# Reordering of weight splits, token mixes and factor stacking across the engines in the seven-product FFN steps

A Trainium2 kernel in raw Bass, reviewed for correctness before it was run.

## The reference

~~~python
import numpy as np
import jax
import jax.numpy as jnp
def _softmax(x, axis=-1):
    return jax.nn.softmax(x, axis=axis)
def _gelu(x):
    return jax.nn.gelu(x, approximate=True)
def _silu(x):
    return jax.nn.silu(x)
def _sigmoid(x):
    return jax.nn.sigmoid(x)
def _layernorm(x, axis=-1, eps=1e-05):
    m = jnp.mean(x, axis=axis, keepdims=True)
    v = jnp.var(x, axis=axis, keepdims=True)
    return (x - m) / jnp.sqrt(v + eps)
def _scatter_add(tgt, idx, src, axis=0):
    return tgt.at[idx].add(src)
def _segment_sum(src, seg, n):
    return jax.ops.segment_sum(src, seg, n)
kernel_name = 'mk_macaron_d1_jaxref_r8_652b7c'
def setup_inputs(seed: int=0):
    np.random.seed(seed)
    _w = jnp.asarray
    def _L0_attn_setup():
        import jax, jax.numpy as jnp
        import numpy as np
        import math
        B, S, DM = (1, 256, 512)
        H, HKV, HD = (32, 8, 128)
        EPS = 1e-06
        NEG_INF = -1e+30
        def _alibi_slopes(n_heads: int) -> np.ndarray:
            start = 2 ** (-2 ** (-(math.log2(n_heads) - 3)))
            return np.array([start * start ** i for i in range(n_heads)], dtype=np.float32)
        def _rmsnorm(t, w):
            tf = t.astype(jnp.float32)
            inv = jax.lax.rsqrt(jnp.mean(tf * tf, axis=-1, keepdims=True) + EPS)
            return (tf * inv * w).astype(t.dtype)
        key = jax.random.key(seed)
        ks = jax.random.split(key, 5)
        std = 0.02
        return {'x': jax.random.normal(ks[0], (B, S, DM), dtype=jnp.float32), 'Wq': jax.random.normal(ks[1], (H * HD, DM), dtype=jnp.float32) * std, 'Wk': jax.random.normal(ks[2], (HKV * HD, DM), dtype=jnp.float32) * std, 'Wv': jax.random.normal(ks[3], (HKV * HD, DM), dtype=jnp.float32) * std, 'Wo': jax.random.normal(ks[4], (H * HD, DM), dtype=jnp.float32).T * (std / math.sqrt(2 * 32)), 'q_norm_w': jnp.ones((HD,), dtype=jnp.float32), 'k_norm_w': jnp.ones((HD,), dtype=jnp.float32)}
    _L0_attn_in = _L0_attn_setup()
    def _L0_ffn_setup():
        import jax, jax.numpy as jnp
        import numpy as np
        B, S, H, I, R = (4, 32, 512, 1792, 4)
        def _anemll_linear(x, w, su, sv):
            w_eff = w * (su @ sv)
            return jnp.einsum('bsh,oh->bso', x, w_eff)
        key = jax.random.key(seed)
        ks = jax.random.split(key, 10)
        sd = 0.02
        return {'x': jax.random.normal(ks[0], (B, S, H), dtype=jnp.float32), 'gate_w': jax.random.normal(ks[1], (I, H), dtype=jnp.float32) * sd, 'gate_su': jax.random.normal(ks[2], (I, R), dtype=jnp.float32) * 0.5, 'gate_sv': jax.random.normal(ks[3], (R, H), dtype=jnp.float32) * 0.5, 'up_w': jax.random.normal(ks[4], (I, H), dtype=jnp.float32) * sd, 'up_su': jax.random.normal(ks[5], (I, R), dtype=jnp.float32) * 0.5, 'up_sv': jax.random.normal(ks[6], (R, H), dtype=jnp.float32) * 0.5, 'down_w': jax.random.normal(ks[7], (H, I), dtype=jnp.float32) * sd, 'down_su': jax.random.normal(ks[8], (H, R), dtype=jnp.float32) * 0.5, 'down_sv': jax.random.normal(ks[9], (R, I), dtype=jnp.float32) * 0.5}
    _L0_ffn_in = _L0_ffn_setup()
    _d = {'L0_attn_x': _L0_attn_in['x'], 'L0_attn_Wq': _L0_attn_in['Wq'], 'L0_attn_Wk': _L0_attn_in['Wk'], 'L0_attn_Wv': _L0_attn_in['Wv'], 'L0_attn_Wo': _L0_attn_in['Wo'], 'L0_attn_q_norm_w': _L0_attn_in['q_norm_w'], 'L0_attn_k_norm_w': _L0_attn_in['k_norm_w'], 'L0_ffn_gate_w': _L0_ffn_in['gate_w'], 'L0_ffn_gate_su': _L0_ffn_in['gate_su'], 'L0_ffn_gate_sv': _L0_ffn_in['gate_sv'], 'L0_ffn_up_w': _L0_ffn_in['up_w'], 'L0_ffn_up_su': _L0_ffn_in['up_su'], 'L0_ffn_up_sv': _L0_ffn_in['up_sv'], 'L0_ffn_down_w': _L0_ffn_in['down_w'], 'L0_ffn_down_su': _L0_ffn_in['down_su'], 'L0_ffn_down_sv': _L0_ffn_in['down_sv']}
    _x0 = _d['L0_attn_x']
    _d['L0_attn_x'] = jax.random.normal(jax.random.fold_in(jax.random.key(seed), 1), (2, 512, 512), dtype=_x0.dtype)
    del _x0
    return _d
def reference(L0_attn_x, L0_attn_Wq, L0_attn_Wk, L0_attn_Wv, L0_attn_Wo, L0_attn_q_norm_w, L0_attn_k_norm_w, L0_ffn_gate_w, L0_ffn_gate_su, L0_ffn_gate_sv, L0_ffn_up_w, L0_ffn_up_su, L0_ffn_up_sv, L0_ffn_down_w, L0_ffn_down_su, L0_ffn_down_sv):
    def _L0_attn_ref(x, Wq, Wk, Wv, Wo, q_norm_w, k_norm_w):
        import jax, jax.numpy as jnp
        import numpy as np
        import math
        B, S, DM = (1, 256, 512)
        H, HKV, HD = (32, 8, 128)
        EPS = 1e-06
        NEG_INF = -1e+30
        def _alibi_slopes(n_heads: int) -> np.ndarray:
            start = 2 ** (-2 ** (-(math.log2(n_heads) - 3)))
            return np.array([start * start ** i for i in range(n_heads)], dtype=np.float32)
        def _rmsnorm(t, w):
            tf = t.astype(jnp.float32)
            inv = jax.lax.rsqrt(jnp.mean(tf * tf, axis=-1, keepdims=True) + EPS)
            return (tf * inv * w).astype(t.dtype)
        b, s, _ = x.shape
        G = H // HKV
        q = (x @ Wq.T).reshape(b, s, H, HD).transpose(0, 2, 1, 3)
        k = (x @ Wk.T).reshape(b, s, HKV, HD).transpose(0, 2, 1, 3)
        v = (x @ Wv.T).reshape(b, s, HKV, HD).transpose(0, 2, 1, 3)
        q = _rmsnorm(q, q_norm_w)
        k = _rmsnorm(k, k_norm_w)
        qg = q.reshape(b, HKV, G, s, HD)
        scores = jnp.einsum('bkgqd,bksd->bkgqs', qg, k) / math.sqrt(HD)
        slopes = jnp.asarray(_alibi_slopes(H)).reshape(HKV, G)
        pos = jnp.arange(s, dtype=jnp.float32)
        rel = pos[None, :] - pos[:, None]
        bias = jnp.where(rel > 0, NEG_INF, slopes[:, :, None, None] * rel)
        attn = jax.nn.softmax(scores + bias[None], axis=-1)
        out = jnp.einsum('bkgqs,bksd->bkgqd', attn, v)
        out = out.reshape(b, H, s, HD).transpose(0, 2, 1, 3).reshape(b, s, H * HD)
        return out @ Wo.T
    def _L0_ffn_ref(x, gate_w, gate_su, gate_sv, up_w, up_su, up_sv, down_w, down_su, down_sv):
        import jax, jax.numpy as jnp
        import numpy as np
        B, S, H, I, R = (4, 32, 512, 1792, 4)
        def _anemll_linear(x, w, su, sv):
            w_eff = w * (su @ sv)
            return jnp.einsum('bsh,oh->bso', x, w_eff)
        a = _anemll_linear(x, gate_w, gate_su, gate_sv)
        b = _anemll_linear(x, up_w, up_su, up_sv)
        d = jax.nn.silu(a) * b
        return _anemll_linear(d, down_w, down_su, down_sv)
    x = L0_attn_x
    x = x + 0.5 * _L0_ffn_ref(_layernorm(x, axis=-1), L0_ffn_gate_w, L0_ffn_gate_su, L0_ffn_gate_sv, L0_ffn_up_w, L0_ffn_up_su, L0_ffn_up_sv, L0_ffn_down_w, L0_ffn_down_su, L0_ffn_down_sv)
    x = x + _L0_attn_ref(_layernorm(x, axis=-1), L0_attn_Wq, L0_attn_Wk, L0_attn_Wv, L0_attn_Wo, L0_attn_q_norm_w, L0_attn_k_norm_w)
    x = x + 0.5 * _L0_ffn_ref(_layernorm(x, axis=-1), L0_ffn_gate_w, L0_ffn_gate_su, L0_ffn_gate_sv, L0_ffn_up_w, L0_ffn_up_su, L0_ffn_up_sv, L0_ffn_down_w, L0_ffn_down_su, L0_ffn_down_sv)
    return x
_drawn_inputs = setup_inputs
def setup_inputs(seed=0):
    import zlib
    import numpy as np
    out = dict(_drawn_inputs(seed))
    spreads = {'L0_attn_q_norm_w': (1.0, 0.2), 'L0_attn_k_norm_w': (1.0, 0.2)}
    factors = {}
    for name, (base, spread) in spreads.items():
        noise = np.random.default_rng([zlib.crc32(name.encode()), seed]).standard_normal(out[name].shape)
        drawn = base * np.exp(spread * noise) if base else spread * noise
        out[name] = jnp.asarray(drawn.astype(out[name].dtype))
    for name, factor in factors.items():
        out[name] = (out[name] * factor).astype(out[name].dtype)
    return out
~~~

## The kernel before

This version passed the check below.

Parts that the change does not touch are left out, as marked.

~~~python
import itertools
from collections import namedtuple
from contextlib import ExitStack
import numpy as np
import concourse.bass as bass
from concourse import mybir
F32, F32R, I32 = mybir.dt.float32, mybir.dt.float32r, mybir.dt.int32
ALU = mybir.AluOpType
ACT = mybir.ActivationFunctionType
AX = mybir.AxisListType
P = 128
BANKS = 8
B, S, DM = 2, 512, 512
KC = DM // P
TB = S // P
H, HKV, HD = 32, 8, 128
G = H // HKV
QW = G * HD
QKW = QW + HD
QKVW = QKW + HD
FI = 1792
R = 4
CH = 2
STACK = 2 * 4 * R
STEPS = FI // P // CH
KINDS = ("gu0", "gu1", "down")
NK = len(KINDS)
LN_EPS, RMS_EPS = 1e-5, 1e-6
MASKED = -1e30
NEWTONS = 3
ROOT_MAGIC = 1597463007.0
SLOPE0 = 2 ** -(2 ** -(np.log2(H) - 3))
assert abs(SLOPE0 ** G - 0.5) < 1e-12
COLS = dict(gu0=2 * DM, gu1=2 * DM, down=CH * DM)
START = dict(gu0=0, gu1=2 * DM, down=4 * DM)
FFN_W = 4 * DM + CH * DM
BLOCK = 2 * 2 * P
assert FFN_W == KC * QKVW and G * DM <= FFN_W
SEVEN = {1: ("a11", "b11", "y"), 2: ("a12", "b21", "x"), 6: ("s2", "t2", "y"), 5: ("s1", "t1", "z"),
         7: ("s3", "t3", "y"), 4: ("a22", "t4", "y"), 3: ("s4", "b22", "z")}
Y_BANKS, Z_BANKS = range(0, 2), range(2, 4)
PLAIN = (0, STEPS - 1), (0,)
A = ("a11", "a12", "a21", "a22")
MIXES = ("t1", "t2", "t3", "t4")
GATED = ((0, 0), (1, 1), (1, 0), (0, 1))
UNITS = HKV * B * TB
LEAD = 4
CHUNKS = KC + 2
AHEAD = CHUNKS - KC
Result = namedtuple("Result", "bank nth")
def build(nc, scaled, x, ffn_w, ffn_fac, ffn_fix, factor_lo, w_qkv, w_o, norm_w, out):
# ... lines 52 to 54 left out
    with ExitStack() as ctx:
        def sb(name, shape, dt=F32, stack=ctx):
            return stack.enter_context(nc.sbuf_tensor(name, [P, *shape], dt))
        def semaphore(name):
            return ctx.enter_context(nc.semaphore(name))
        full = [semaphore(f"full{i}") for i in range(BANKS)]
        evac = [semaphore(f"evac{i}") for i in range(BANKS)]
        banks = [ctx.enter_context(nc.psum_tensor(f"bank{i}", [P, 512], F32)) for i in range(BANKS)]
        x_in = [semaphore(f"x_in{t}") for t in range(B * TB)]
        fix_in, norm_in, x_out = semaphore("fix_in"), semaphore("norm_in"), semaphore("x_out")
        w_in = {k: semaphore(f"w_in_{k}") for k in (*KINDS, "qkv", "o")}
        w_out = {k: semaphore(f"w_out_{k}") for k in KINDS}
        fac_in = {k: semaphore(f"fac_in_{k}") for k in KINDS}
        fix_hi, fac_hi, ffn_hi, qkv_hi, o_hi = (semaphore(f"{n}_hi") for n in ("fix", "fac", "ffn", "qkv", "o"))
        xn_hi, d_hi_done, kT_hi_done, qT_hi_done, probT_hi_done, oT_hi_done = (
            semaphore(f"{n}_hi_done") for n in ("xn", "d", "kT", "qT", "probT", "oT"))
        rows_copied, v_hi_done, exp_done, prob_done = (semaphore(n) for n in ("rows_copied", "v_hi_done", "exp_done", "prob_done"))
        fix_lo, fac_lo, ffn_lo, qkv_lo, o_lo = (semaphore(f"{n}_lo") for n in ("fix", "fac", "ffn", "qkv", "o"))
        xn_pool_done = semaphore("xn_pool_done")
        squares_done, rows_normed, bias_done, q_scale_done, ident_done, zeroed = (
            semaphore(n) for n in ("squares_done", "rows_normed", "bias_done", "q_scale_done", "ident_done", "zeroed"))
        weights_mixed, whole_done = semaphore("weights_mixed"), semaphore("whole_done")
        mix_done, mix_hi_done, mix_lo_done, silu_done, product_done = (
            semaphore(n) for n in ("mix_done", "mix_hi_done", "mix_lo_done", "silu_done", "product_done"))
        xn_done, d_done, sums_done, root_done, ln_root_done, inverse_done, own = (
            semaphore(n) for n in ("xn_done", "d_done", "sums_done", "root_done", "ln_root_done", "inverse_done", "own"))
# ... lines 81 to 86 left out
        ROOTS = 2 * (G + 1)
# ... lines 88 to 96 left out
        LEFT, RIGHT = lo_rows[:, 0:1], lo_rows[:, 1:2]
# ... lines 98 to 143 left out
        def unit(n):
            g, bi = divmod(n, B * TB)
            return g, *divmod(bi, TB)
        def seven(p, s):
            return s not in PLAIN[p]
        def gate_nth(p, s, c, b):
            return (p * STEPS + s) * CH * B + (GATED.index((c, b)) if seven(p, s) else b * CH + c)
        SCALES = [(0, kind) for kind in KINDS] + [(1, kind) for kind in KINDS] + [(2, "gu0"), (2, "gu1")]
        for s in range(2, STEPS - 1):
            SCALES += [(s + 1, "gu0"), (s + 1, "gu1"), (s, "down")]
        SCALES.append((STEPS - 1, "down"))
        SPLITS = []
        for p in range(2):
            SPLITS += [(p, 0, block) for block in (*A, "d0", "d1")] + [(p, 1, "a11"), (p, 1, "a12")]
            for s in range(1, STEPS):
                downs = [(p, s, "d0"), (p, s, "d1")]
                if not seven(p, s):
                    SPLITS += downs
                    continue
                SPLITS += [(p, s, block) for block in ("a22", "s2", "s1", "s3", "s4")]
                after = [(p, s + 1, "a11"), (p, s + 1, "a12")] if s + 1 < STEPS else []
                SPLITS += downs + after if s == 1 else after + downs
                if after and not seven(p, s + 1):
                    SPLITS += [(p, s + 1, "a21"), (p, s + 1, "a22")]
        def split_nth(p, s, block):
            return SPLITS.index((p, s, block))
        def kind_of(block):
            return "down" if block[0] == "d" else "gu0" if block in ("a11", "a12") else "gu1"
        def place(p, block):
            raw, h, l = room[p]
            mixed, mixed_h, mixed_l, _ = more[p]
            if block[0] in "ad":
                at = ("a11", "a12", "a21", "a22", "d0", "d1").index(block)
                return tuple(t[:, at * BLOCK:(at + 1) * BLOCK] for t in (raw, h, l))
            m = int(block[1]) - 1
            if block == "s3":
                return mixed[:, m, :], *place(p, "a21")[1:]
            at = ("s1", "s2", "s4").index(block)
            return mixed[:, m, :], mixed_h[:, at, :], mixed_l[:, at, :]
        def sevens(p, s):
            return sum(seven(*at) for at in itertools.product(range(2), range(STEPS)) if at <= (p, s))
        def xn_nth(L, b, t):
            return (L * B + b) * TB + t
        XN_DVE = [(L, b, t) for L, b in ((0, 0), (0, 1), (1, 0), (1, 1), (2, 1)) for t in range(TB)]
        XN_POOL = [(2, 0, t) for t in range(TB)]
        LN_ORDER = [(0, 0, 0), (0, 1, 0), (1, 0, 0), (1, 1, 0), (2, 0, 0), (2, 1, 0)]
        MIX_ORDER = (0, 2, 1, 3)
# ... lines 191 to 197 left out
        def tensor_program():
            made, taken, rotation = [0] * BANKS, [0] * BANKS, [range(BANKS)]
            def result(*key, bank=None):
# ... lines 201 to 207 left out
                return r, banks[r.bank]
            def matmul3(bank, left, right, first, last, more=False):
                (lh, ll), (rh, rl) = left, right
                pe.matmul(bank, lh, rh, start=first, stop=False, skip_group_check=more)
                pe.matmul(bank, lh, rl, start=False, stop=False, skip_group_check=more)
                return pe.matmul(bank, ll, rh, start=False, stop=last, skip_group_check=more)
            def scale_weights(s, kind):
                pe.wait_ge(fac_lo, SCALES.index((s, kind)) + 1)
                if s == 0:
                    pe.wait_ge(fix_lo, 2 if kind == "down" else 1)
                for half in range(2):
                    r, bank = result("scale", s, kind, half)
# ... lines 220 to 252 left out
            def down(p, s, b, blocks=range(TB)):
                _, w_h, w_l = room[p]
                _, _, d_hi, d_lo = gated[p]
                pe.wait_ge(ffn_lo, split_nth(p, s, "d1") + 1)
                pe.wait_ge(d_done, max(gate_nth(p, s, c, b) for c in range(CH)) + 1)
                for t in blocks:
# ... lines 259 to 266 left out
            def product(p, s, m):
                block, tokens, sum_in = SEVEN[m]
                _, w_h, w_l = place(p, block)
                pe.wait_ge(ffn_lo, split_nth(p, s, block) + 1)
                if tokens in MIXES:
                    at = MIXES.index(tokens)
# ... lines 273 to 453 left out
        def scalar_program():
            def load_first():
# ... lines 456 to 458 left out
                act.dma_start(fac_raw["gu0"], ffn_fac[0, 0]).then_inc(fac_in["gu0"], 16)
            def stack_factors(s, kind):
                act.wait_ge(fac_in[kind], 16 * (s + 1))
                if s:
                    r = results["scale", s - 1, kind, 1]
                    act.wait_ge(full[r.bank], r.nth)
                act.activation(fac[kind], fac_raw[kind], ACT.Copy, scale=LEFT if kind == "down" else RIGHT).then_inc(fac_hi, 1)
            def split(p, s, *blocks):
                for block in blocks:
                    raw, h, _ = place(p, block)
                    kind = kind_of(block)
                    if block[0] == "s":
                        act.wait_ge(weights_mixed, 4 * sevens(p, s) - 4 + int(block[1]))
                    elif p == 0:
                        r = results["scale", s, kind, (0 if block in ("a11", "a21", "d0") else 1)]
# ... lines 474 to 509 left out
            def silu_of(p, s, c, b):
                silu, _, _, _ = gated[p]
                at = GATED.index((c, b))
                if (c, b) == (1, 0):
                    r = results["product", p, s, 4, 0]
                    act.wait_ge(full[r.bank], r.nth)
                    act.activation(silu[:, at % 2, :], banks[r.bank][:, :], ACT.Silu).then_inc(evac[r.bank], 1)
                else:
                    r = results["product", p, s, {0: 2, 1: 5, 3: 3}[at], 0]
                    act.wait_ge(evac[r.bank], r.nth)
                    act.activation(silu[:, at % 2, :], silu[:, at % 2, :], ACT.Silu).then_inc(silu_done, 1)
            def product_hi(p, s, c, b):
                _, d, d_hi, _ = gated[p]
                at = GATED.index((c, b))
                if (c, b) == (1, 0):
                    r = results["product", p, s, 4, 1]
                    act.wait_ge(evac[r.bank], r.nth)
                else:
                    act.wait_ge(product_done, 3 * sevens(p, s) - 2 + min(at, 2))
                act.copy(d_hi[:, c, b, :], d[:, at % 2, :]).then_inc(d_hi_done, 1)
            def mix_hi(p, *ats):
                for at in ats:
                    act.wait_ge(mix_done, p * len(MIXES) + MIX_ORDER.index(at) + 1)
                    act.copy(mixes[p][0][:, at, :, :], mixed_tokens(at)).then_inc(mix_hi_done, 1)
            def ffn_first(p):
                gate_up(p, 0, 0, 0)
                gate_up(p, 0, 1, 0)
                turn_normed(2 * p, 1)
                if p == 0:
                    for kind in KINDS:
                        stack_factors(1, kind)
                gate_up(p, 0, 0, 1)
                split(p, 1, "a11", "a12")
                gate_up(p, 0, 1, 1)
                mix_hi(p, 0, 1)
            def ffn_second(p):
                partial_sum(p, 1, 1, 0)
                partial_sum(p, 1, 1, 1)
                split(p, 1, "a22", "s2")
                silu_of(p, 1, 0, 0)
                product_hi(p, 1, 0, 0)
                split(p, 1, "s1")
                mix_hi(p, 2, 3)
                split(p, 1, "s3", "s4", "d0", "d1")
                if p == 0:
                    stack_factors(2, "gu0")
                    stack_factors(2, "gu1")
                partial_sum(p, 1, 6, 0)
                partial_sum(p, 1, 6, 1)
                partial_sum(p, 1, 7, 0)
                silu_of(p, 1, 1, 1)
                partial_sum(p, 1, 7, 1)
                silu_of(p, 1, 1, 0)
                product_hi(p, 1, 1, 1)
                split(p, 2, "a11")
                product_hi(p, 1, 1, 0)
                split(p, 2, "a12")
            def ffn_step(p, s):
                after = s + 1 < STEPS
                silu_of(p, s - 1, 0, 1)
                partial_sum(p, s, 1, 0)
                product_hi(p, s - 1, 0, 1)
                partial_sum(p, s, 1, 1)
                split(p, s, "a22", "s2", "s1", "s3", "s4")
                if p == 0:
                    stack_factors(s + 1, "gu0")
                if after:
                    split(p, s + 1, "a11")
                silu_of(p, s, 0, 0)
                if after:
                    split(p, s + 1, "a12")
                if p == 0:
                    stack_factors(s + 1, "gu1")
                partial_sum(p, s, 6, 0)
                product_hi(p, s, 0, 0)
                partial_sum(p, s, 6, 1)
                if p == 0:
                    stack_factors(s, "down")
                split(p, s, "d0", "d1")
                partial_sum(p, s, 7, 0)
                silu_of(p, s, 1, 1)
                partial_sum(p, s, 7, 1)
                silu_of(p, s, 1, 0)
                product_hi(p, s, 1, 1)
                product_hi(p, s, 1, 0)
                if after and not seven(p, s + 1):
                    split(p, s + 1, "a21", "a22")
            def ffn_last(p):
                if p == 0:
                    silu_of(p, STEPS - 2, 0, 1)
                    product_hi(p, STEPS - 2, 0, 1)
                    stack_factors(STEPS - 1, "down")
                    gate_up(p, STEPS - 1, 0, 0)
                    split(p, STEPS - 1, "d0", "d1")
                    split_qkv(0, range(KC))
                    gate_up(p, STEPS - 1, 1, 0)
                    gate_up(p, STEPS - 1, 0, 1)
                    gate_up(p, STEPS - 1, 1, 1)
                else:
                    silu_of(p, STEPS - 1, 0, 1)
                    product_hi(p, STEPS - 1, 0, 1)
            def from_ffn_to_attention():
                turn_normed(1, 0)
                for n in range(LEAD):
# ... lines 614 to 619 left out
            def split_qkv(g, chunks):
                act.wait_ge(w_in["qkv"], 16 * (g + 1))
                for k in chunks:
                    if g * KC + k >= CHUNKS:
                        r = results["kv", (g - 1 if k >= AHEAD else g - 2) * B * TB + B * TB - 1]
                        act.wait_ge(full[r.bank], r.nth)
                    act.copy(qkv_h[(g * KC + k) % CHUNKS], qkv_raw[:, k, :]).then_inc(qkv_hi, 1)
# ... lines 627 to 731 left out
        def vector_program():
# ... lines 733 to 766 left out
            def normalize(L, b, blocks=range(TB)):
                dve.wait_ge(ln_root_done, LN_ORDER.index((L, b, blocks[0])) + 1)
                for t in blocks:
# ... lines 770 to 772 left out
                    dve.tensor_scalar(xn[:, t, :], xr[:, b * TB + t, :], mv[:, b * TB + t, 0:1], ln_root[:, t:t + 1],
                                      ALU.subtract, ALU.mult).then_inc(xn_done, 1)
            def scale_weights(s, kind):
                raw = early_room[0]
# ... lines 777 to 782 left out
            def turn_normed(L, b, blocks=range(TB)):
                for t in blocks:
# ... lines 785 to 787 left out
                    dve.tensor_tensor(xnT_lo[:, :, cols], banks[r.bank][:, :].rearrange("p (k c) -> p k c", k=KC),
                                      xnT_hi[:, :, cols].bitcast(F32), ALU.subtract).then_inc(evac[r.bank], 1)
            def gate_up(p, s, c, b):
                silu, d, d_hi, d_lo = gated[p]
# ... lines 792 to 795 left out
                dve.wait_ge(d_hi_done, gate_nth(p, s, c, b) + 1)
                dve.tensor_tensor(d_lo[:, c, b, :], d[:, c, :], d_hi[:, c, b, :].bitcast(F32), ALU.subtract).then_inc(d_done, 1)
            def down(p, s, b, blocks=range(TB)):
                for t in blocks:
                    r = results["down", p, s, b, t]
                    row = xr[:, b * TB + t, :]
                    dve.wait_ge(full[r.bank], r.nth)
                    dve.scalar_tensor_tensor(row, banks[r.bank][:, :], 0.5, row, ALU.mult, ALU.add).then_inc(evac[r.bank], 1)
                    if p == 0 and s == STEPS - 1:
                        dve.wait_ge(evac[r.bank], r.nth)
                        statistics(b * TB + t)
            def add_up(p, s, c, b, half):
                silu, d, _, _ = gated[p]
                at = GATED.index((c, b))
# ... lines 810 to 816 left out
                dve.tensor_tensor((d if half else silu)[:, at % 2, :], banks[r.bank][:, :],
                                  more[p][3][:, (1, 6, 7).index(before), half, :], ALU.add).then_inc(evac[r.bank], 1)
            def gated_product(p, s, c, b):
                silu, d, _, _ = gated[p]
                at = GATED.index((c, b))
                if (c, b) == (1, 0):
# ... lines 823 to 826 left out
                    dve.tensor_tensor(d[:, at % 2, :], banks[up.bank][:, :], silu[:, at % 2, :], ALU.mult).then_inc(evac[up.bank], 1)
                else:
                    up = results["product", p, s, {0: 2, 1: 5, 3: 3}[at], 1]
                    dve.wait_ge(evac[up.bank], up.nth)
                    dve.wait_ge(silu_done, 3 * sevens(p, s) - 2 + min(at, 2))
                    dve.tensor_tensor(d[:, at % 2, :], d[:, at % 2, :], silu[:, at % 2, :], ALU.mult).then_inc(product_done, 1)
            def product_lo(p, s, c, b):
                _, d, d_hi, d_lo = gated[p]
                at = GATED.index((c, b))
                dve.wait_ge(d_hi_done, gate_nth(p, s, c, b) + 1)
                dve.tensor_tensor(d_lo[:, c, b, :], d[:, at % 2, :], d_hi[:, c, b, :].bitcast(F32), ALU.subtract).then_inc(d_done, 1)
            def added_product(p, s, c, b):
                add_up(p, s, c, b, 0)
                add_up(p, s, c, b, 1)
                gated_product(p, s, c, b)
            def mix_tokens(p, *ats):
                b11, b21, b12, b22 = (whole[b][:, k:k + 2, :] for b, k in ((0, 0), (0, 2), (1, 0), (1, 2)))
                for at in ats:
# ... lines 845 to 851 left out
                    left, right = ((b12, b11), (b22, b11), (b22, b12), (b21, b22))[at]
                    dve.tensor_tensor(mixed_tokens(at), left, right, ALU.subtract).then_inc(mix_done, 1)
            def mix_lo(p, *ats):
                for at in ats:
                    t_h, t_l = (t[:, at, :, :] for t in mixes[p])
                    dve.wait_ge(mix_hi_done, p * len(MIXES) + at + 1)
                    dve.tensor_tensor(t_l, mixed_tokens(at), t_h.bitcast(F32), ALU.subtract).then_inc(mix_lo_done, 1)
            def ffn_first(p):
                if p == 0:
                    normalize(0, 1)
                gate_up(p, 0, 0, 0)
                if p == 1:
                    normalize(2, 1)
                gate_up(p, 0, 1, 0)
                turn_normed(2 * p, 1)
                down(p, 0, 0)
                mix_tokens(p, 0, 2)
                gate_up(p, 0, 0, 1)
                if p == 0:
                    scale_weights(1, "gu0")
                mix_tokens(p, 1)
                gate_up(p, 0, 1, 1)
                if p == 0:
                    scale_weights(1, "gu1")
                mix_tokens(p, 3)
                mix_lo(p, 0, 1)
            def ffn_second(p):
                added_product(p, 1, 0, 0)
                product_lo(p, 1, 0, 0)
                down(p, 0, 1)
                mix_lo(p, 2, 3)
                if p == 0:
                    scale_weights(1, "down")
                added_product(p, 1, 1, 1)
                if p == 0:
                    scale_weights(2, "gu0")
                gated_product(p, 1, 1, 0)
                product_lo(p, 1, 1, 1)
                product_lo(p, 1, 1, 0)
                if p == 0:
                    scale_weights(2, "gu1")
            def ffn_step(p, s):
                added_product(p, s - 1, 0, 1)
                product_lo(p, s - 1, 0, 1)
                down(p, s - 1, 0)
                if p == 0:
                    scale_weights(s + 1, "gu0")
                added_product(p, s, 0, 0)
                product_lo(p, s, 0, 0)
                if p == 0:
                    scale_weights(s + 1, "gu1")
                down(p, s - 1, 1)
                if p == 0:
                    scale_weights(s, "down")
                added_product(p, s, 1, 1)
                gated_product(p, s, 1, 0)
                product_lo(p, s, 1, 1)
                product_lo(p, s, 1, 0)
            def ffn_last(p):
                if p == 0:
                    added_product(p, STEPS - 2, 0, 1)
                    product_lo(p, STEPS - 2, 0, 1)
                    down(p, STEPS - 2, 0)
# ... lines 915 to 918 left out
                    down(p, STEPS - 1, 0)
                else:
                    added_product(p, STEPS - 1, 0, 1)
                    product_lo(p, STEPS - 1, 0, 1)
                    down(p, STEPS - 1, 0)
# ... lines 924 to 946 left out
            def values_lo(n):
# ... lines 948 to 950 left out
                dve.tensor_tensor(v_l[:, b, t, :], banks[r.bank][:, HD:2 * HD], v_h[:, b, t, :].bitcast(F32),
                                  ALU.subtract).then_inc(evac[r.bank], 1)
            def sum_squares(n):
                dve.wait_ge(squares_done, n + 1)
                dve.tensor_reduce(sums[:, n % 2, :], square[:, n % 2, :, :], AX.X, ALU.add).then_inc(sums_done, 1)
            def pair_roots(n):
                dve.wait_ge(sums_done, n + 2)
# ... lines 958 to 961 left out
            def turn_rows(n):
# ... lines 963 to 965 left out
                dve.scalar_tensor_tensor(qT_l[:, :, :], banks[r.bank][:, :].rearrange("p (h q) -> p h q", h=G), q_scale[:, g:g + 1],
                                         qT_h[:, :, :].bitcast(F32), ALU.mult, ALU.subtract).then_inc(evac[r.bank], 1)
                r = results["turn_k", n]
                cols = slice(t * P, (t + 1) * P)
                dve.wait_ge(kT_hi_done, n + 1)
                dve.tensor_tensor(kT_l[:, cols], banks[r.bank][:, 0:P], kT_h[:, cols].bitcast(F32), ALU.subtract).then_inc(evac[r.bank], 1)
            def scores(n):
                g, _, i = unit(n)
                keys = (i + 1) * P
                for h in range(G):
                    r = results["scores", n, h]
                    dve.wait_ge(full[r.bank], r.nth)
                    dve.tensor_tensor_reduce(prob[:, h, 0:keys], banks[r.bank][:, 0:keys], bias[:, h, S - keys:S],
                                             -(2.0 ** -g), -MASKED, ALU.add, ALU.min, neg_top[:, h:h + 1]).then_inc(evac[r.bank], 1)
            def invert_sums(n):
                dve.wait_ge(exp_done, n + 1)
                dve.reciprocal(inverse[:, :], total[:, :]).then_inc(inverse_done, 1)
            def turn_probabilities(n):
                for j in range(unit(n)[2] + 1):
                    r = results["turn_prob", n, j]
                    dve.wait_ge(probT_hi_done, probT_nth(n, j) + 1)
                    dve.tensor_tensor(probT_l[:, j, :, :], banks[r.bank][:, :].rearrange("p (h q) -> p h q", h=G),
                                      probT_h[:, j, :, :].bitcast(F32), ALU.subtract).then_inc(evac[r.bank], 1)
            def weigh_values(n):
                r = results["values", n]
                dve.wait_ge(oT_hi_done, n + 1)
                dve.tensor_tensor(oT_l[:, :, :], banks[r.bank][:, :].rearrange("p (h q) -> p h q", h=G), oT_h[:, :, :].bitcast(F32),
                                  ALU.subtract).then_inc(evac[r.bank], 1)
            def project_out(n):
                _, b, t = unit(n)
                r = results["out", n]
                row = xr[:, b * TB + t, :]
                dve.wait_ge(full[r.bank], r.nth)
                dve.tensor_tensor(row, banks[r.bank][:, :], row, ALU.add).then_inc(evac[r.bank], 1)
            def output_statistics(n):
                _, b, t = unit(n)
# ... lines 1002 to 1037 left out
            turn_normed(0, 0)
            scale_weights(0, "gu1")
            scale_weights(0, "down")
            for t in range(TB, B * TB):
# ... lines 1042 to 1061 left out
            ffn_last(1)
        def pool_program():
            def rest(lo, raw, hi):
                return pool.tensor_tensor(lo, raw, hi.bitcast(F32), ALU.subtract)
            def stack_factors(s, kind):
                pool.wait_ge(fac_hi, SCALES.index((s, kind)) + 1)
                rest(fac[kind], fac_raw[kind], fac[kind]).then_inc(fac_lo, 1)
            def split(p, s, *blocks):
                for block in blocks:
                    raw, h, l = place(p, block)
                    pool.wait_ge(ffn_hi, split_nth(p, s, block) + 1)
                    rest(l, raw, h).then_inc(ffn_lo, 1)
            def mix_weights(p, s):
                if p == 0:
                    r = results["scale", s, "gu1", 1]
                    pool.wait_ge(evac[r.bank], r.nth)
                else:
                    pool.wait_ge(w_in["gu0"], 16 * (STEPS + s + 1))
                    pool.wait_ge(w_in["gu1"], 16 * (STEPS + s + 1))
                    if s == 1:
                        r = results["out", UNITS - 1]
                        pool.wait_ge(full[r.bank], r.nth)
                if s > 1:
                    pool.wait_ge(ffn_lo, split_nth(p, s - 1, "s4") + 1)
                a11, a12, a21, a22, s1, s2, s3, s4 = (place(p, block)[0] for block in (*A, "s1", "s2", "s3", "s4"))
                before = 4 * sevens(p, s) - 4
                pool.tensor_tensor(s1, a21, a22, ALU.add).then_inc(weights_mixed, 1)
                pool.wait_ge(weights_mixed, before + 1)
                pool.tensor_tensor(s2, s1, a11, ALU.subtract).then_inc(weights_mixed, 1)
                pool.tensor_tensor(s3, a11, a21, ALU.subtract).then_inc(weights_mixed, 1)
                pool.wait_ge(weights_mixed, before + 2)
                pool.tensor_tensor(s4, a12, s2, ALU.subtract).then_inc(weights_mixed, 1)
            def whole_tokens(p):
                r = results["xn", 2 * p, 0, TB - 1]
                pool.wait_ge(evac[r.bank], r.nth)
                r = results["xn", 2 * p, 1, TB - 1]
                pool.wait_ge(full[r.bank], r.nth)
                for k in (0, 2):
                    pool.tensor_tensor(whole[0][:, k:k + 2, :], xnT_hi[:, k:k + 2, 0:S].bitcast(F32), xnT_lo[:, k:k + 2, 0:S].bitcast(F32),
                                       ALU.add).then_inc(whole_done, 1)
            def normalize(L, b):
                pool.wait_ge(ln_root_done, LN_ORDER.index((L, b, 0)) + 1)
                for t in range(TB):
                    r = results["xn", L - 1, 1, t]
                    pool.wait_ge(full[r.bank], r.nth)
                    pool.tensor_scalar(xn[:, t, :], xr[:, b * TB + t, :], mv[:, b * TB + t, 0:1], ln_root[:, t:t + 1],
                                       ALU.subtract, ALU.mult).then_inc(xn_pool_done, 1)
            def split_qkv(g, chunks):
                for k in chunks:
# ... lines 1111 to 1128 left out
            def slot(n):
# ... lines 1130 to 1132 left out
                if n + 2 < UNITS:
                    norm_rows(n + 2)
                if n + LEAD < UNITS:
                    square_rows(n + LEAD)
                elif n < UNITS - 1:
                    if n == UNITS - 3:
                        normalize(2, 0)
                    split(1, 0, *(("a11", "a12"), ("a21", "a22"), ("d0", "d1"))[n + LEAD - UNITS])
                if g < HKV - 1 and at == LEAD - 2:
                    split_qkv(g + 1, range(AHEAD))
                if g < HKV - 1 and at == LEAD - 1:
                    split_qkv(g + 1, range(AHEAD, KC))
            def ffn(p):
                if p == 0:
                    stack_factors(1, "gu0")
                whole_tokens(p)
                if p == 0:
                    stack_factors(1, "gu1")
                    stack_factors(1, "down")
                split(p, 1, "a11", "a12")
                mix_weights(p, 1)
                split(p, 1, "a22", "s2", "s1", "s3", "s4", "d0", "d1")
                if p == 0:
                    stack_factors(2, "gu0")
                    stack_factors(2, "gu1")
                split(p, 2, "a11", "a12")
                mix_weights(p, 2)
                for s in range(2, STEPS):
                    after = s + 1 < STEPS
                    if not seven(p, s):
                        continue
                    split(p, s, "a22", "s2", "s1", "s3", "s4")
                    if p == 0:
                        stack_factors(s + 1, "gu0")
                    if after:
                        split(p, s + 1, "a11", "a12")
                    if p == 0:
                        stack_factors(s + 1, "gu1")
                        stack_factors(s, "down")
                    if after and seven(p, s + 1):
                        mix_weights(p, s + 1)
                    split(p, s, "d0", "d1")
                    if after and not seven(p, s + 1):
                        split(p, s + 1, "a21", "a22")
                if p == 0:
                    stack_factors(STEPS - 1, "down")
                    split(p, STEPS - 1, "d0", "d1")
            pool.memset(fix_all[:, :].bitcast(F32), 0.0).then_inc(zeroed, 1)
            for kind in KINDS:
                pool.memset(fac_all[kind][:, :].bitcast(F32), 0.0).then_inc(zeroed, 1)
            pool.memset(ident[:, :], 0.0).then_inc(ident_done, 1)
            pool.wait_ge(ident_done, 1)
            pool.affine_select(out=ident[:, :], in_=ident[:, :], compare_op=ALU.not_equal, fill=1.0,
                               base=0, pattern=[[-1, P]], channel_multiplier=1).then_inc(ident_done, 1)
            pool.wait_ge(fix_hi, 1)
            rest(fix[:, 0:DM], fix_raw[:, 0:DM], fix[:, 0:DM]).then_inc(fix_lo, 1)
            stack_factors(0, "gu0")
            stack_factors(0, "gu1")
            pool.wait_ge(fix_hi, 2)
            rest(fix[:, DM:2 * DM], fix_raw[:, DM:2 * DM], fix[:, DM:2 * DM]).then_inc(fix_lo, 1)
            stack_factors(0, "down")
            split(0, 0, *A, "d0", "d1")
            ffn(0)
            split_qkv(0, range(KC))
# ... lines 1197 to 1220 left out
        def sync_program():
            def load_factors(s, kind):
                if s:
                    sp.wait_ge(fac_lo, SCALES.index((s - 1, kind)) + 1)
                sp.dma_start(fac_raw[kind], ffn_fac[s, KINDS.index(kind)]).then_inc(fac_in[kind], 16)
            def wait_for_room(p, s, kind):
                if kind == "gu0" and seven(p, s - 1):
                    sp.wait_ge(weights_mixed, 4 * sevens(p, s - 1))
                else:
                    sp.wait_ge(ffn_lo, split_nth(p, s - 1, {"gu0": "a12", "gu1": "a22", "down": "d1"}[kind]) + 1)
            def load_ffn(s, kind):
                if s:
# ... lines 1233 to 1247 left out
            def load_qkv(g):
                if g:
                    sp.wait_ge(o_lo, g * G)
                else:
                    r = results["product", 0, STEPS - 2, 4, 1]
                    sp.wait_ge(full[r.bank], r.nth)
# ... lines 1254 to 1260 left out
            load_ffn(0, "gu0")
            for kind in KINDS[1:]:
                sp.dma_start(fac_raw[kind], ffn_fac[0, KINDS.index(kind)]).then_inc(fac_in[kind], 16)
            for t in range(TB):
                sp.wait_ge(x_in[t], 16)
            load_ffn(0, "gu1")
            load_ffn(0, "down")
            for t in range(TB, B * TB):
                sp.dma_start(xr[:, t, :], x_rows[t]).then_inc(x_in[t], 16)
            sp.dma_start(norm_ws[:, :], norm_w).then_inc(norm_in, 16)
            for kind in KINDS:
                load_factors(1, kind)
            for kind in KINDS:
                keep_scaled(0, kind)
            for kind in KINDS:
                load_ffn(1, kind)
            for s in range(1, STEPS - 1):
                if s == 1:
                    keep_scaled(1, "gu0")
                    keep_scaled(1, "gu1")
                else:
                    load_factors(s, "down")
                load_factors(s + 1, "gu0")
                load_factors(s + 1, "gu1")
                load_ffn(s + 1, "gu0")
                load_ffn(s + 1, "gu1")
                if s == 1:
                    keep_scaled(s, "down")
                    load_ffn(s + 1, "down")
                keep_scaled(s + 1, "gu0")
                keep_scaled(s + 1, "gu1")
                if s > 1:
                    keep_scaled(s, "down")
                    load_ffn(s + 1, "down")
            load_factors(STEPS - 1, "down")
            load_qkv(0)
            keep_scaled(STEPS - 1, "down")
            load_o(0)
            for g in range(HKV - 1):
                load_qkv(g + 1)
                load_o(g + 1)
            sp.wait_ge(o_lo, HKV * G)
            for kind in KINDS:
                load_scaled(0, kind)
            for s in range(1, STEPS):
                load_scaled(s, "gu0")
                load_scaled(s, "gu1")
                load_scaled(s, "down")
            for b in range(B):
# ... lines 1310 to 1319 left out
def kernel(**inputs):
# ... lines 1321 to 1334 left out
    four = lambda t: np.tile(t, (1, half // R, 1))
# ... lines 1336 to 1340 left out
    ffn_fix[:half, :DM], ffn_fix[half:, :DM] = (np.tile(a[f"ffn_{n}_sv"], (half // R, 1)) for n in ("gate", "up"))
    ffn_fix[:half, DM:] = np.tile(a["ffn_down_su"].T, (half // R, 1))
# ... lines 1343 to 1353 left out
    args = [nc.dram_tensor(name, v.shape, mybir.dt.from_np(v.dtype), kind="ExternalInput").ap() for name, v in arrays.items()]
    args.append(nc.dram_tensor("y", (B, S, DM), F32, kind="ExternalOutput").ap())
    scaled = nc.dram_tensor("scaled", (STEPS, P, FFN_W), F32, kind="Internal").ap()
# ... lines 1357 to 1359 left out
~~~

## The change

The change shortens stalls at the start of the seven-product steps and between them. In step 1 the blocks `s1`, `s2`, `s3` are split before `a22` and `s4`, and the token mixes and their high and low parts are made earlier. Pool's `mix_weights` can run in two halves, and in the second FFN pass it runs before `whole_tokens`. The scale factors are loaded and stacked about a step ahead, through `stack_ahead` on ScalarE and GpSimd and through moved `load_factors` calls on the sync queue.

~~~diff
--- before.py
+++ after.py
@@ -159,9 +159,9 @@
                 downs = [(p, s, "d0"), (p, s, "d1")]
                 if not seven(p, s):
                     SPLITS += downs
                     continue
-                SPLITS += [(p, s, block) for block in ("a22", "s2", "s1", "s3", "s4")]
+                SPLITS += [(p, s, block) for block in (("s1", "s2", "s3", "a22", "s4") if s == 1 else ("a22", "s2", "s1", "s3", "s4"))]
                 after = [(p, s + 1, "a11"), (p, s + 1, "a12")] if s + 1 < STEPS else []
                 SPLITS += downs + after if s == 1 else after + downs
                 if after and not seven(p, s + 1):
                     SPLITS += [(p, s + 1, "a21"), (p, s + 1, "a22")]
@@ -538,20 +538,24 @@
                 if p == 0:
                     for kind in KINDS:
                         stack_factors(1, kind)
                 gate_up(p, 0, 0, 1)
+                mix_hi(p, 0, 1)
                 split(p, 1, "a11", "a12")
+                mix_hi(p, 2, 3)
                 gate_up(p, 0, 1, 1)
-                mix_hi(p, 0, 1)
+            def stack_ahead(s):
+                if seven(0, s):
+                    stack_factors(s + 1, "gu0")
+                    stack_factors(s + 1, "gu1")
+                stack_factors(s, "down")
             def ffn_second(p):
                 partial_sum(p, 1, 1, 0)
                 partial_sum(p, 1, 1, 1)
-                split(p, 1, "a22", "s2")
+                split(p, 1, "s1", "s2")
                 silu_of(p, 1, 0, 0)
                 product_hi(p, 1, 0, 0)
-                split(p, 1, "s1")
-                mix_hi(p, 2, 3)
-                split(p, 1, "s3", "s4", "d0", "d1")
+                split(p, 1, "s3", "a22", "s4", "d0", "d1")
                 if p == 0:
                     stack_factors(2, "gu0")
                     stack_factors(2, "gu1")
                 partial_sum(p, 1, 6, 0)
@@ -563,43 +567,40 @@
                 product_hi(p, 1, 1, 1)
                 split(p, 2, "a11")
                 product_hi(p, 1, 1, 0)
                 split(p, 2, "a12")
+                if p == 0:
+                    stack_ahead(2)
             def ffn_step(p, s):
                 after = s + 1 < STEPS
                 silu_of(p, s - 1, 0, 1)
                 partial_sum(p, s, 1, 0)
                 product_hi(p, s - 1, 0, 1)
                 partial_sum(p, s, 1, 1)
                 split(p, s, "a22", "s2", "s1", "s3", "s4")
-                if p == 0:
-                    stack_factors(s + 1, "gu0")
                 if after:
                     split(p, s + 1, "a11")
                 silu_of(p, s, 0, 0)
                 if after:
                     split(p, s + 1, "a12")
-                if p == 0:
-                    stack_factors(s + 1, "gu1")
                 partial_sum(p, s, 6, 0)
                 product_hi(p, s, 0, 0)
                 partial_sum(p, s, 6, 1)
-                if p == 0:
-                    stack_factors(s, "down")
                 split(p, s, "d0", "d1")
                 partial_sum(p, s, 7, 0)
                 silu_of(p, s, 1, 1)
                 partial_sum(p, s, 7, 1)
                 silu_of(p, s, 1, 0)
                 product_hi(p, s, 1, 1)
                 product_hi(p, s, 1, 0)
+                if p == 0:
+                    stack_ahead(s + 1)
                 if after and not seven(p, s + 1):
                     split(p, s + 1, "a21", "a22")
             def ffn_last(p):
                 if p == 0:
                     silu_of(p, STEPS - 2, 0, 1)
                     product_hi(p, STEPS - 2, 0, 1)
-                    stack_factors(STEPS - 1, "down")
                     gate_up(p, STEPS - 1, 0, 0)
                     split(p, STEPS - 1, "d0", "d1")
                     split_qkv(0, range(KC))
                     gate_up(p, STEPS - 1, 1, 0)
@@ -864,25 +865,26 @@
                     normalize(2, 1)
                 gate_up(p, 0, 1, 0)
                 turn_normed(2 * p, 1)
                 down(p, 0, 0)
-                mix_tokens(p, 0, 2)
+                mix_tokens(p, 0, 2, 1, 3)
                 gate_up(p, 0, 0, 1)
                 if p == 0:
                     scale_weights(1, "gu0")
-                mix_tokens(p, 1)
+                mix_lo(p, 0, 1)
                 gate_up(p, 0, 1, 1)
                 if p == 0:
                     scale_weights(1, "gu1")
-                mix_tokens(p, 3)
-                mix_lo(p, 0, 1)
             def ffn_second(p):
-                added_product(p, 1, 0, 0)
+                add_up(p, 1, 0, 0, 0)
+                add_up(p, 1, 0, 0, 1)
+                mix_lo(p, 2)
+                down(p, 0, 1)
+                gated_product(p, 1, 0, 0)
                 product_lo(p, 1, 0, 0)
-                down(p, 0, 1)
-                mix_lo(p, 2, 3)
                 if p == 0:
                     scale_weights(1, "down")
+                mix_lo(p, 3)
                 added_product(p, 1, 1, 1)
                 if p == 0:
                     scale_weights(2, "gu0")
                 gated_product(p, 1, 1, 0)
@@ -1070,9 +1072,9 @@
                 for block in blocks:
                     raw, h, l = place(p, block)
                     pool.wait_ge(ffn_hi, split_nth(p, s, block) + 1)
                     rest(l, raw, h).then_inc(ffn_lo, 1)
-            def mix_weights(p, s):
+            def mix_weights(p, s, first=True, second=True):
                 if p == 0:
                     r = results["scale", s, "gu1", 1]
                     pool.wait_ge(evac[r.bank], r.nth)
                 else:
@@ -1084,14 +1086,16 @@
                 if s > 1:
                     pool.wait_ge(ffn_lo, split_nth(p, s - 1, "s4") + 1)
                 a11, a12, a21, a22, s1, s2, s3, s4 = (place(p, block)[0] for block in (*A, "s1", "s2", "s3", "s4"))
                 before = 4 * sevens(p, s) - 4
-                pool.tensor_tensor(s1, a21, a22, ALU.add).then_inc(weights_mixed, 1)
-                pool.wait_ge(weights_mixed, before + 1)
-                pool.tensor_tensor(s2, s1, a11, ALU.subtract).then_inc(weights_mixed, 1)
-                pool.tensor_tensor(s3, a11, a21, ALU.subtract).then_inc(weights_mixed, 1)
-                pool.wait_ge(weights_mixed, before + 2)
-                pool.tensor_tensor(s4, a12, s2, ALU.subtract).then_inc(weights_mixed, 1)
+                if first:
+                    pool.tensor_tensor(s1, a21, a22, ALU.add).then_inc(weights_mixed, 1)
+                    pool.wait_ge(weights_mixed, before + 1)
+                    pool.tensor_tensor(s2, s1, a11, ALU.subtract).then_inc(weights_mixed, 1)
+                if second:
+                    pool.tensor_tensor(s3, a11, a21, ALU.subtract).then_inc(weights_mixed, 1)
+                    pool.wait_ge(weights_mixed, before + 2)
+                    pool.tensor_tensor(s4, a12, s2, ALU.subtract).then_inc(weights_mixed, 1)
             def whole_tokens(p):
                 r = results["xn", 2 * p, 0, TB - 1]
                 pool.wait_ge(evac[r.bank], r.nth)
                 r = results["xn", 2 * p, 1, TB - 1]
@@ -1141,42 +1145,49 @@
                 if g < HKV - 1 and at == LEAD - 2:
                     split_qkv(g + 1, range(AHEAD))
                 if g < HKV - 1 and at == LEAD - 1:
                     split_qkv(g + 1, range(AHEAD, KC))
+            def stack_ahead(s):
+                if seven(0, s):
+                    stack_factors(s + 1, "gu0")
+                    stack_factors(s + 1, "gu1")
+                stack_factors(s, "down")
             def ffn(p):
                 if p == 0:
-                    stack_factors(1, "gu0")
+                    for kind in KINDS:
+                        stack_factors(1, kind)
+                else:
+                    mix_weights(p, 1)
                 whole_tokens(p)
-                if p == 0:
-                    stack_factors(1, "gu1")
-                    stack_factors(1, "down")
                 split(p, 1, "a11", "a12")
-                mix_weights(p, 1)
-                split(p, 1, "a22", "s2", "s1", "s3", "s4", "d0", "d1")
+                if p == 0:
+                    mix_weights(p, 1, second=False)
+                split(p, 1, "s1", "s2")
+                if p == 0:
+                    mix_weights(p, 1, first=False)
+                split(p, 1, "s3", "a22", "s4", "d0", "d1")
                 if p == 0:
                     stack_factors(2, "gu0")
                     stack_factors(2, "gu1")
                 split(p, 2, "a11", "a12")
+                if p == 0:
+                    stack_ahead(2)
                 mix_weights(p, 2)
                 for s in range(2, STEPS):
                     after = s + 1 < STEPS
                     if not seven(p, s):
                         continue
                     split(p, s, "a22", "s2", "s1", "s3", "s4")
-                    if p == 0:
-                        stack_factors(s + 1, "gu0")
                     if after:
                         split(p, s + 1, "a11", "a12")
-                    if p == 0:
-                        stack_factors(s + 1, "gu1")
-                        stack_factors(s, "down")
                     if after and seven(p, s + 1):
                         mix_weights(p, s + 1)
                     split(p, s, "d0", "d1")
+                    if p == 0:
+                        stack_ahead(s + 1)
                     if after and not seven(p, s + 1):
                         split(p, s + 1, "a21", "a22")
                 if p == 0:
-                    stack_factors(STEPS - 1, "down")
                     split(p, STEPS - 1, "d0", "d1")
             pool.memset(fix_all[:, :].bitcast(F32), 0.0).then_inc(zeroed, 1)
             for kind in KINDS:
                 pool.memset(fac_all[kind][:, :].bitcast(F32), 0.0).then_inc(zeroed, 1)
@@ -1277,23 +1288,24 @@
             for s in range(1, STEPS - 1):
                 if s == 1:
                     keep_scaled(1, "gu0")
                     keep_scaled(1, "gu1")
-                else:
-                    load_factors(s, "down")
-                load_factors(s + 1, "gu0")
-                load_factors(s + 1, "gu1")
+                    load_factors(2, "gu0")
+                    load_factors(2, "gu1")
                 load_ffn(s + 1, "gu0")
                 load_ffn(s + 1, "gu1")
                 if s == 1:
                     keep_scaled(s, "down")
                     load_ffn(s + 1, "down")
+                if seven(0, s + 1):
+                    load_factors(s + 2, "gu0")
+                    load_factors(s + 2, "gu1")
+                load_factors(s + 1, "down")
                 keep_scaled(s + 1, "gu0")
                 keep_scaled(s + 1, "gu1")
                 if s > 1:
                     keep_scaled(s, "down")
                     load_ffn(s + 1, "down")
-            load_factors(STEPS - 1, "down")
             load_qkv(0)
             keep_scaled(STEPS - 1, "down")
             load_o(0)
             for g in range(HKV - 1):
~~~

## The check

The check is the build for the chip, then a run in the instruction-level simulator with its race detector on. The run must end, and the outputs must be finite and agree with the reference within bounds. The ways it can end:

A. it passes
B. a data race: two accesses to the same memory (SBUF, PSUM or DRAM) that nothing orders, a PSUM bank conflict among them
C. a semaphore race: a wait that different increments can meet, or an increment or clear that is not ordered with a wait and can change what the wait sees
D. deadlock or hang: instructions wait on each other for ever, whether the build finds the cycle, the simulator stops, or the run times out
E. NaN or inf turns up in an output or on the way
F. wrong values: finite, but they differ from the reference by more than the check allows
G. a read of memory that was never written or still holds another tile's data, or an access out of bounds
H. the build refuses the kernel: no space, an operand or instruction that the hardware rules do not allow, or a check of the builder such as low-precision accumulation
I. the chip stops the program with an error

## The review, before the run

Constants: STEPS = 7. `seven` holds for steps 1–5 in pass 0 and 1–6 in pass 1.

**Raw weight columns `a11`/`a12` (kind `gu0`), the riskiest buffer.** Each pass has one raw copy, `room[p][0]`, reloaded every step. ScalarE's `split` and Pool's `rest(l, raw, h)` read it, and so does `mix_weights`. The visible guard for the next load is `wait_for_room`: `if kind == "gu0" and seven(p, s - 1): sp.wait_ge(weights_mixed, 4 * sevens(p, s - 1))`. That count covers the split reads only if Pool finishes `split(p, s, "a11", "a12")` before it mixes.

- Pass 0, step 1: split `a11`/`a12`, mix first half, split `s1`/`s2`, mix second half. The count reaches 4 after the splits. Safe.
- Steps 2 and up, both passes: `split(p, s + 1, "a11", "a12")` still precedes `mix_weights(p, s + 1)`. Safe.
- Pass 1, step 1: `else: mix_weights(p, 1)` now runs before `whole_tokens(p)` and `split(p, 1, "a11", "a12")`. Here `sevens(1, 1)` = 6 and `before` = 20, so the four mixes raise `weights_mixed` to 24. The load for (1, 2, `gu0`) waits for exactly 24.

The sync queue reaches that load after `load_scaled(1, "down")`, whose room guard is (1, 0, `d1`), split in the last attention slots. So the load can start when the mixes end.

At that point ScalarE may still have `gate_up(1,0,0,0)`, `gate_up(1,0,1,0)`, `turn_normed`, `gate_up(1,0,0,1)` and `mix_hi(1, 0, 1)` ahead of its `split(p, 1, "a11", "a12")`. Pool still has `whole_tokens(1)`, which waits for the last transpose of batch 1. Neither split is ordered before the DMA write to its raw input. The splits' inputs can be step-2 weights, so values would be wrong too, but the race comes first.

The body of `load_scaled` is not shown. An extra wait there on `ffn_lo` for (1, 1, `a12`) would close this, and the old Pool order made such a wait unnecessary.

**`gu1` room.** The wait is on the `a22` split. In both passes Pool reaches it after `s1` and `s3` have read `a21`. Safe.

**Split order.** `SPLITS` for step 1 is `s1, s2, s3, a22, s4, d0, d1`, then (2, `a11`), (2, `a12`). ScalarE and Pool both follow it, so the `ffn_hi`/`ffn_lo` counts match.

**Factors.** `SCALES` runs (3,gu0), (3,gu1), (2,down), …, (6,gu0), (6,gu1), (5,down), (6,down). `stack_ahead(2)` to `stack_ahead(6)` produce exactly this on both engines, and `stack_ahead(6)` emits only `down`.
- Loads keep step order per kind.
- `load_factors` waits for Pool's previous low part; `stack_factors` waits for the previous scale product. No reuse in flight.
- SP loads (3,gu0), (3,gu1) and (2,down) in its s = 1 trip, before `stack_ahead(2)` needs them. Its waits `fac_lo` ≥ 7 and 8 are met by Pool's step-2 stacking. No cycle found.

**Token mixes.** `mix_tokens(p, 0, 2, 1, 3)` keeps `MIX_ORDER`. `mix_hi` and `mix_lo` still run 0, 1, 2, 3, so `mix_done` and `mix_hi_done` hold. No visible line ties the mix destinations to a buffer that the later `gate_up` still uses.

**DVE in `ffn_second`.** `gated_product(1,0,0)` now follows `down(p, 0, 1)`. ScalarE's `product_hi` therefore waits longer, and `s3` is split after it. The old DVE order made `mix_lo(2)`, the operand of product 7, after that `down`, so PE must issue the `down` before product 7. No cycle follows. The `product_done` order is unchanged.

**Shapes, dtypes and numerics.** No operand or arithmetic changes.

Least trust: `mix_weights(p, 1)` placed ahead of the `a11`/`a12` split in pass 1.

A 0.07, B 0.80, C 0.01, D 0.05, E 0.01, F 0.03, G 0.01, H 0.01, I 0.01

Forecast: B

## The result

The version failed with a data race.

~~~text
RaceCondition: Single-core race (core 0)
READ(raw_late) without proper synchronization with prior op WRITE(raw_late) that updates w_in_gu0 to 160, but this READ only waited on w_in_gu0 >= 144. The prior op is SDMA packets on HWDGE queue of SP (qSPDynamicHW) engines 0,1,2,3,4,5,6,7,8,9,10,11,12,13,14,15 (#92 on engine 0).
Prior Instruction I-16453 :  SP DMACopy wait:S[w_out_gu0]>=48 out=[dt.float32@raw_late_set:[[3072, 128], [1, 1024]]] in=[dt.float32@scaled_set+786432:[[3072, 128], [1, 1024]]] queue=qSPDynamicHW mode=Copy oob_is_err=True cce_op=AluOpType.bypass single_packet=False ant_dge_precooked=True  update:S[w_in_gu0]+=16
Current Instruction I-11364 : ACT TensorCopy wait:S[full5]>=130 out=[dt.float32r@w_h_late_set:[[3072, 128], [1, 512]]] in=[dt.float32@raw_late_set:[[3072, 128], [1, 512]]]  update:S[ffn_hi]++1
~~~

## The repair

A later version passed the same check. Against the failing version:

~~~diff
--- before.py
+++ after.py
@@ -1231,19 +1231,19 @@
             ffn(1)
         def sync_program():
             def load_factors(s, kind):
                 if s:
                     sp.wait_ge(fac_lo, SCALES.index((s - 1, kind)) + 1)
                 sp.dma_start(fac_raw[kind], ffn_fac[s, KINDS.index(kind)]).then_inc(fac_in[kind], 16)
             def wait_for_room(p, s, kind):
                 if kind == "gu0" and seven(p, s - 1):
                     sp.wait_ge(weights_mixed, 4 * sevens(p, s - 1))
-                else:
+                if kind != "gu0" or s - 1 <= 1:
                     sp.wait_ge(ffn_lo, split_nth(p, s - 1, {"gu0": "a12", "gu1": "a22", "down": "d1"}[kind]) + 1)
             def load_ffn(s, kind):
                 if s:
                     wait_for_room(0, s, kind)
                     sp.wait_ge(w_out[kind], 16 * s)
                 cols = slice(START[kind], START[kind] + COLS[kind])
                 sp.dma_start(early_room[0][:, cols], ffn_w[s, :, cols]).then_inc(w_in[kind], 16)
             def keep_scaled(s, kind):
                 r = results["scale", s, kind, 1]
~~~

## Why

The fault is one new order on Pool combined with a guard that did not change. In `ffn(p)` the new code runs `else: mix_weights(p, 1)` before `whole_tokens(p)` and before `split(p, 1, "a11", "a12")`. Against the reads of the old raw `a11`/`a12` columns by Pool and ScalarE, the load that overwrites them is held only by `if kind == "gu0" and seven(p, s - 1): sp.wait_ge(weights_mixed, 4 * sevens(p, s - 1))`.

Under the old order that one count covered every read by ScalarE and Pool. Pool ran its `rest(l, raw, h)` for both blocks ahead of its mixes. Each `rest` had itself waited on `ffn_hi`, so ScalarE's copies were done too. After the change, in pass 1 step 1 the count covers only the reads made by `mix_weights`.

The numbers are these. `seven` holds for five steps in pass 0 and for step 1 of pass 1, so `sevens(1, 1)` is 6. The four mixes take `weights_mixed` from 20 to 24, and the load of step 2 waits for exactly 24. Nothing in that wait mentions the splits of `a11` and `a12`.

The message names the same pair.
- **The write.** Each load adds 16 to `w_in_gu0`. Seven loads belong to pass 0, so 160 is the tenth load, which is pass 1 step 2. Its source offset 786432 is 2 × 128 × 3072, the start of step 2 in `scaled`.
- **The read.** The ACT copy takes the first 512 columns of `raw_late`, which is block `a11`. It had waited for 144, the ninth load, which is pass 1 step 1.

So the copy meant for step 1's weights is not ordered before the DMA that replaces them. The tool lists the write as the prior operation.

The repair replaces `else:` with `if kind != "gu0" or s - 1 <= 1:`. For pass 1, step 2, `gu0`, the sync queue now waits for 24 on `weights_mixed` and also for `ffn_lo` at `split_nth(1, 1, "a12") + 1`. Pass 0 puts 57 entries in `SPLITS` and step 0 of pass 1 adds six. That puts (1, 1, `a12`) at index 64, and the wait is for 65.

`ffn_lo` rises only after Pool's low part of a block, and Pool waits on ScalarE's `ffn_hi` first. The wait for 65 therefore covers both engines' reads of both blocks. The mix reads stay covered by the other wait. This is a real ordering edge, so it cures the race and does not merely silence the check.

The other cases behave as follows under the new condition.
- At `s` = 1, `seven(p, 0)` is false, so `gu0` gets the same wait as before.
- At pass 0, step 2 the extra wait is redundant, because Pool still splits `a11`/`a12` before it mixes.
- From `s` = 3 on, `gu0` keeps the `weights_mixed` wait alone. That is enough, since `split(p, s + 1, "a11", "a12")` still precedes `mix_weights(p, s + 1)`.
- `gu1` and `down` wait as they did.

The repair leaves the new `SPLITS` order, `stack_ahead`, the factor loads, the token mixes and the DVE order untouched, and the repaired version passes. They are not part of this fault.

Moving `mix_weights(1, 1)` back behind the split would also restore the order; not run. The evidence does not settle whether outputs would have been wrong in the failing run, nor whether Pool's own read would have been reported next. The body of `load_scaled` is left out. That the repair works through `wait_for_room` shows that the pass 1 loads use that guard.

## On a chip

Yes, it can do harm: the DMA can replace step 1's raw `a11`/`a12` while ScalarE or Pool has still to split them, so products 1 and 2 would use step 2's weights, or a mixture, beside mixes made from step 1's. This rests on the code and on the Trainium skill's architecture page, which says that engines run independently and that unsynchronised access to the same memory is a real hazard. No run shows whether the timing falls that way on a chip.

## The review in hindsight

The review named the fault and forecast the right letter. The deciding step was to ask what the unchanged guard really counts: "That count covers the split reads only if Pool finishes `split(p, s, "a11", "a12")` before it mixes." It then tested that condition for each pass and step and found the one exception, `else: mix_weights(p, 1)` ahead of the split, with the value 24 on both sides of the wait.

The tool's message confirms the buffer, the block `a11`, the step pair and the ScalarE reader. The review also said that an extra wait on `ffn_lo` for (1, 1, `a12`) would close the gap. That is the wait the repair adds, through `wait_for_room`.

Its clearances of the split order, the factor order and the DVE order agree with the repaired version, which keeps all of them and passes. The DVE clearance leaned on inference about the PE order, since that part of the PE program is left out. The repaired version's pass supports the conclusion.

## What to carry to other kernels

When one semaphore guards the reuse of a buffer, list every reader and ask which program order lets that single count stand for all of them. Moving the instruction that raises the count ahead of another reader on the same engine breaks the guard for that reader unless something else orders it, although neither the wait nor the count changes. When work is hoisted for overlap, recheck each wait on the hoisted increments in every pass and step, and add a wait for each reader that the order no longer covers.
